# A change to a kernel

A Trainium2 kernel in raw Bass. Each change is traced through the code before it is run; then its result is given, and at the end why.

## The inputs

From the reference program:

~~~python
kernel_name = 'mk_vit_tower_cls_d1_tok_img256_r4_d1f86f'
~~~

The reference program's inputs, by name, type and shape:

~~~text
x: float32 [64, 64, 64, 1]
cls_tok: float32 [1, 1, 64]
L0_tok_p_w: float32 [3, 32]
L0_tok_p_b: float32 [32]
L0_tok_fw1: float32 [4, 32, 32, 12, 12, 2]
L0_tok_fw2: float32 [4, 32, 32, 12, 12, 2]
L0_tok_w_w: float32 [4, 32, 32]
L0_tok_w_b: float32 [4, 32]
L0_tok_bn_g: float32 [4, 32]
L0_tok_bn_b: float32 [4, 32]
L0_tok_q_w: float32 [32, 1]
L0_tok_q_b: float32 [1]
L0_attn_kln_weight: float32 [8, 1, 8]
L0_attn_kln_bias: float32 [8, 1, 8]
L0_attn_vln_weight: float32 [8, 1, 8]
L0_attn_vln_bias: float32 [8, 1, 8]
L0_ffn_router_w: float32 [8, 64]
L0_ffn_w1: float32 [8, 64, 64]
L0_ffn_b1: float32 [8, 64]
L0_ffn_w2: float32 [8, 64, 64]
L0_ffn_b2: float32 [8, 64]
~~~

## The kernel

This version passes the check below. Parts that the changes do not touch are left out, as marked.

~~~python
import numpy as np
import concourse.bass as bass
from concourse import mybir
from contextlib import ExitStack
BATCH, SIDE, CHANNELS, LAYERS = 64, 64, 32, 4
KX_HALF, KY = 12, 12
KX = 2 * KX_HALF
KYH = KY // 2
POSITIONS = SIDE * SIDE
SAMPLES = BATCH * POSITIONS
# ... lines 11 to 16 stand in the diff
HEADS, HEAD_DIM = 8, 8
DIM = HEADS * HEAD_DIM
# ... lines 19 to 24 left out
def transform_tables():
    kx = np.concatenate([np.arange(KX_HALF), [-KX_HALF], -np.arange(1, KX_HALF)]).astype(np.float64)
    ky = np.arange(KY, dtype=np.float64)
# ... lines 28 to 30 left out
    for half in range(2):
# ... lines 32 to 35 left out
    fyt = np.zeros((QUAD, 32, 2, 32))
    for half in range(2):
# ... lines 38 to 46 left out
    ang = 2 * np.pi * np.outer(kx, pos) / SIDE
    ix = np.zeros((2, KX, 2, SIDE))
# ... lines 49 to 55 stand in the diff
    iy = np.zeros((2, 64, 2, SIDE))
    for x in range(2):
        rows = np.stack([weight * np.cos(ang), -weight * np.sin(ang)], axis=1).reshape(2 * KY, SIDE)
# ... lines 59 to 61 left out
def shape_tables():
# ... lines 63 to 65 left out
    p = np.arange(128)
# ... lines 67 to 73 stand in the diff
    sign = np.zeros((128, 1), np.float32)
# ... lines 75 to 83 left out
def tower_kernel(nc, images, p_rows, p_cols, mode_w, conv_w, conv_t, layer_cols, q_cols, cls_tok, head_rows,
# ... lines 85 to 92 left out
    dram = lambda name, shape: nc.dram_tensor(name, shape, fp32, kind="Internal").ap()
    maps_d = dram("maps", [PASSES, QUADS, 128, POSITIONS])
# ... lines 95 to 98 left out
    tok_d = dram("token_maps", [BATCH, 8, 512])
    ctx = ExitStack()
    with ctx:
        def sem(name):
# ... lines 103 to 114 stand in the diff
        A_MODES = 0
        A_RING = A_MODES + BATCH * KY * KX_HALF
        A_OUT = A_RING + RING * 768
        A_P = A_OUT + 2 * POSITIONS
        A_G = A_P + POSITIONS
# ... lines 120 to 123 left out
        half = lambda tile, h: tile[:, 2048 * h:2048 * h + 2048]
# ... lines 125 to 129 left out
        modes_run = view(A_MODES, BATCH * 144).rearrange("p (b t n) -> p b t n", t=2, n=72)
        ring = [view(A_RING + 768 * i, 768).rearrange("p (k n) -> p k n", k=KX_HALF) for i in range(RING)]
        xhalf = [view(A_G + 2048 * s, 2048) for s in range(2)]
        gtile = [t.rearrange("p (x n) -> p x n", x=16) for t in xhalf]
# ... lines 134 to 137 left out
        img = view(A_P, POSITIONS)
        first_map = view(A_OUT, POSITIONS)
# ... lines 140 to 149 stand in the diff
        g_last = view(A_RING + 3328, 1024).rearrange("p (x b) -> p x b", x=16)
        lines = view(A_RING, 2048)
        stream = [*buf_b, *buf_a, view(A_MODES, POSITIONS), view(A_MODES + POSITIONS, POSITIONS)]
        top = [A_SMALL]
        def take(n):
            top[0] += n
            return view(top[0] - n, n)
        fy = take(192).rearrange("p (h n) -> p h n", h=2)
        fx = take(48)
        fyt = take(64).rearrange("p (h n) -> p h n", h=2)
        fx2 = take(192).rearrange("p (r n) -> p r n", r=2)
        ix = take(128)
        iy = take(128)
        MASKS = 128 + 128 + 32 + 64 + 8 + 32 + 3 + 64
        masks = take(MASKS)
        ident, average, image_of = masks[:, 0:128], masks[:, 128:256], masks[:, 256:288]
        head_mask, falling, split_rows = masks[:, 288:352], masks[:, 352:360], masks[:, 360:392]
        sign, real, ones, line = masks[:, 392:393], masks[:, 393:394], masks[:, 394:395], masks[:, 395:459]
        conv_all = take(128 * (LAYERS + 1))
        wbd = [conv_all[:, 128 * l:128 * l + 128] for l in range(LAYERS)]
# ... lines 170 to 175 left out
        p0c, prc = take(32), take(32)
        sums_x2 = take(64)
# ... lines 178 to 183 left out
        cols2 = take(2)
        (x2_sum, m_sum, pair_sum, zero_sum, r1, r2, r3, mean, var, root, inv, t2, t4, qp, q4, qbias, eps_col,
# ... lines 186 to 192 stand in the diff
        top[0] += 4 * SLOTS + 3 * SLOTS * HEADS
        assert top[0] <= ARENA, top[0]
        layer_in = sem("layer_in")
        tables_in, late_in, zeroed, grids_in = sem("tables_in"), sem("late_in"), sem("zeroed"), sem("grids_in")
# ... lines 197 to 207 stand in the diff
        x2_full, x2_ev = sem("x2_full"), sem("x2_ev")
        mix_st, kx_in = sems("mix_st"), sems("kx_in")
        ix_full, ix_ev, ix_st, ix_head = sem("ix_full"), sems("ix_ev"), sems("ix_st"), sem("ix_head")
        cols_ready, cols_full, var_ready, root_ready = (sem("cols_ready"), sem("cols_full"), sem("var_ready"),
                                                        sem("root_ready"))
        norm_ready = sem("norm_ready")
# ... lines 214 to 221 stand in the diff
        z_ready = sem("z_ready")
        pm_full, pm_ev, pm_st = sem("pm_full"), sem("pm_ev"), sem("pm_st")
        kl_in, xl_full, xl_ev, xl_st, gl_in = sem("kl_in"), sem("xl_full"), sem("xl_ev"), sem("xl_st"), sem("gl_in")
        stream_in, fin_full = sems("stream_in", 6), sem("fin_full")
        bank_full, bank_ev, line_st = sem("bank_full"), sem("bank_ev"), sem("line_st")
        vchain = sem("vchain")
        COLS = SLOTS * DIM
        MAPS = (BATCH // 2) * DIM
        TCOLS = SLOTS * 128
        as_slots = lambda t: t.rearrange("p (s d) -> p s d", d=DIM)
        as_heads = lambda t: t.rearrange("p (g d) -> p g d", d=HEAD_DIM)
        top[0] = A_P
        h0, n1, dev, sq, kk, vk, hsum = (take(COLS) for _ in range(7))
# ... lines 235 to 280 left out
        GROUPS = ((0, 8), (8, 8))
        tok_st = sems("tok_st", len(GROUPS))
# ... lines 283 to 304 left out
                sp.dma_start(b2[8 * i:8 * i + 8], b2_rows).then_inc(tok_in, 16)
# ... lines 306 to 314 stand in the diff
                sp.wait_ge(out_ready, i + 1)
# ... lines 316 to 529 left out
        def vector_chain(dve, links):
            def link(ins):
                links[0] += 1
                ins.then_inc(vchain, 1)
# ... lines 534 to 540 stand in the diff
                vector_first_norms(dve, link, a, n, 2 * i + 1)
            dve.wait_ge(fin_full, QUADS)
# ... lines 543 to 658 left out
        UP = (*range(QUADS),)
        DOWN = (14, 15, 12, 13, 8, 9, 10, 11, 4, 5, 6, 7, 0, 1, 2, 3)
        BACK = (2, 3, 0, 1, *range(4, QUADS))
        ORDER = (UP, DOWN, BACK)
        KEPT = 2
        MOVED = (QUADS - KEPT) // 2
        def h_in(l, i):
            return (buf_a, buf_b)[l % 2][i % 2]
        def h_out(l, i):
            return (buf_b, buf_a)[l % 2][i % 2]
        def mixed(l, p):
# ... lines 670 to 688 stand in the diff
            return QUADS // 2 * l + q // 2
        def mode_of(l, ky):
            return KY * l + ky
        def mix_order(l):
# ... lines 693 to 701 left out
# ... lines 702 to 711 stand in the diff
            for dst, src in ((img[0:BATCH, :], images), (fy.rearrange("p h n -> p (h n)"), fy_d), (fx, fx_d),
                             (masks, masks_d), (p0, p_rows[0:1, :].broadcast_to([128, 32]))):
# ... lines 714 to 717 left out
# ... lines 718 to 742 stand in the diff
# ... lines 743 to 761 left out
            def store_inverse(l, ky):
                for g in range(2):
                    sp.wait_ge(ix_ev[g], mode_of(l, ky) + 1)
                if ky < KY - 1:
# ... lines 766 to 772 stand in the diff
                      .then_inc(ld[i % 2][h], 16)
# ... lines 774 to 779 left out
            def mix(l):
# ... lines 781 to 792 left out
                store_columns(KY - 1, *((HEAD, 2048) if head(l)[0] == 0 else (0, 2048 - HEAD)), ix_st[1])
                sp.wait_ge(ix_st[1], 16 * KYH * (l + 1))
# ... lines 795 to 807 stand in the diff
            for l in range(PASSES):
# ... lines 809 to 811 left out
            CONSUMED = [*FIRST, *range(QUADS - 2)]
# ... lines 813 to 821 stand in the diff
# ... lines 822 to 825 left out
            for k in range(6, QUADS):
                sp.wait_ge(fin_full, k - 5)
# ... lines 828 to 835 stand in the diff
# ... lines 836 to 840 left out
        def _(pool):
# ... lines 842 to 844 left out
            def negate(l, ky):
                pool.wait_ge(w_in[ky % RING], 16 * (KY // RING * l + ky // RING + 1))
# ... lines 847 to 852 stand in the diff
                    pool.dma_start(wbd[l][32 * j:32 * j + 32, 32 * j:32 * j + 32], conv_w[l]).then_inc(layer_in, 16)
# ... lines 854 to 867 left out
            for j in range(QUAD):
# ... lines 869 to 876 stand in the diff
                negate(0, ky)
            def place(l, batch):
# ... lines 879 to 881 left out
                for t in range(2):
                    for j in range(2):
                        for r in range(2):
# ... lines 885 to 893 stand in the diff
# ... lines 894 to 931 left out
        def _(act):
# ... lines 933 to 954 left out
# ... lines 955 to 967 stand in the diff
                return last_modes[:, ky].rearrange("p (h k b) -> p h k b", h=2, b=BATCH)
            def mix(l):
                for what, n in mix_order(l):
                    if what == "mix":
# ... lines 972 to 977 left out
                        src = ps[:, 2 * (n % 2):2 * (n % 2) + 2, 0:384]
                        nc.scalar.copy(mixed_target(l, n), src.rearrange("p h (k b) -> p h k b", b=BATCH))\
                            .then_inc(mix_ev, 1)
# ... lines 981 to 1014 stand in the diff
                    act.wait_ge(modes_st[batch % 2], 256 * staged(l, batch))
# ... lines 1016 to 1036 stand in the diff
            act.wait_ge(pm_full, 2)
            nc.scalar.copy(packed[0:64, 2048:2560], ps[0:64, 4, :]).then_inc(pm_ev, 1)
# ... lines 1039 to 1046 stand in the diff
                    .then_inc(bank_ev, 1)
# ... lines 1048 to 1051 left out
        def _(pe):
# ... lines 1053 to 1131 left out
            def mix(l):
# ... lines 1133 to 1135 left out
                    pe.wait_ge(gam_read, 1)
# ... lines 1137 to 1143 stand in the diff
                        mode_products(l, n)
                    elif what == "inverse":
# ... lines 1146 to 1216 stand in the diff
            def x_transform(l, q, b):
                pe.wait_ge(y_turned, 2 * quad_of(l, q) + 2)
                for y in range(3 * b, 3 * b + 3):
                    for r in range(2):
# ... lines 1221 to 1245 stand in the diff
            nc.tensor.matmul(ps[:, 7, 0:1], shift[LAYERS - 1].broadcast_to([128, 128]), q4, start=True, stop=True)\
# ... lines 1247 to 1260 left out
            for k, q in enumerate(CONSUMED):
                if k >= 2:
                    pe.wait_ge(stream_in[k % 6], 16 * ((k - 2) // 6 + 1 if k % 6 >= 2 else k // 6))
# ... lines 1264 to 1270 stand in the diff
                    pe.wait_ge(kl_in, 64)
                    pe.wait_ge(pm_ev, 2)
                    for b in range(2):
                        last = nc.tensor.matmul(ps[:, 5 + b, 0:384], ix[0:48, :], kx_last[0:48, 384 * b:384 * b + 384],
# ... lines 1275 to 1292 stand in the diff
            links = [0]
            def link(ins):
                links[0] += 1
                ins.then_inc(vchain, 1)
                dve.wait_ge(vchain, links[0])
# ... lines 1298 to 1309 left out
            nc.vector.transpose(first_map.rearrange("p (h c x) -> p x h c", h=2, x=SIDE),
                                img.rearrange("p (x h y) -> p x h y", h=2, x=SIDE)).then_inc(img_turned, 1)
            exp3 = expand.rearrange("p (b c) -> p b c", c=CHANNELS)
# ... lines 1313 to 1319 stand in the diff
                dve.wait_ge(part_full, h + 1)
# ... lines 1321 to 1351 left out
            nc.vector.tensor_copy(gam_all, ps[:, 2, 0:6]).then_inc(gam_read, 1)
# ... lines 1353 to 1367 stand in the diff
            link(tt(f1, ag, s_xg, ALU.mult))
# ... lines 1369 to 1439 left out
            def mix(l):
# ... lines 1441 to 1448 stand in the diff
# ... lines 1449 to 1452 left out
                    else:
# ... lines 1454 to 1473 stand in the diff
# ... lines 1474 to 1485 left out
            nc.vector.tensor_copy(f1, ps[:, 6, 0:1]).then_inc(q_read, 1)
# ... lines 1487 to 1493 stand in the diff
          "router_t", "w1_t", "b1_cols", "w2_rows", "b2_rows", "fy", "fx", "fyt", "fx2", "ix", "iy", "grids", "masks",
# ... lines 1495 to 1509 left out
    fy, fx, fyt, fx2, ix, iy = transform_tables()
# ... lines 1511 to 1533 left out
~~~

## The check

Each version is built for the chip and then run in the instruction-level simulator with its race detector on. The run must end, and the outputs must be finite and agree with the reference within bounds. A version can fail by a data race, a semaphore race, a deadlock, NaN or inf, wrong values, a read of memory that it has not written, or a refusal by the build. The simulator fills memory that was never written with NaN and refuses most reads of bytes that still belong to an earlier tile.

## Change 1, to the kernel above

~~~diff
--- before.py
+++ after.py
@@ -11,6 +11,7 @@
 QUAD = 4
 QUADS = BATCH // QUAD
 FEATURE_ROWS = 3
+FEATURED = 28
 PASSES = LAYERS - 1
 RING = 6
 BN_EPS = 1e-5
@@ -49,7 +50,7 @@
     ix[0, :, 0], ix[1, :, 0] = np.cos(ang), -np.sin(ang)
     ix[0, :, 1], ix[1, :, 1] = np.sin(ang), np.cos(ang)
     ix2 = np.zeros((128, 128))
-    ix = ix.reshape(48, 2, SIDE // 4, 2, 2).transpose(0, 3, 2, 1, 4)
+    ix = ix.reshape(48, 2, 2, SIDE // 4, 2).transpose(0, 2, 3, 1, 4)
     ix2[0:48] = ix2[64:112] = (ix / SIDE).reshape(48, 128)
     ang = 2 * np.pi * np.outer(ky, pos) / SIDE
     weight = np.where(ky == 0, 1.0, 2.0)[:, None] / SIDE
@@ -67,7 +68,7 @@
     ident = np.eye(128, dtype=np.float32)
     average = (p[:, None] % 32 == p[None, :] % 32).astype(np.float32) / QUAD
     image_of = (p[:, None] // 32 == np.arange(32)[None, :]).astype(np.float32)
-    split_rows = (p[:, None] % 64 == np.arange(32)[None, :]).astype(np.float32)
+    split_rows = ((p[:, None] % 32 == np.arange(32)[None, :]) & (np.arange(32) < FEATURED)[None, :]).astype(np.float32)
     head = np.arange(64) // HEAD_DIM
     heads = (head[:, None] == head[None, :]).astype(np.float32) / np.float32(TOKENS)
     heads = np.concatenate([heads, heads])
@@ -103,12 +104,10 @@
             return ctx.enter_context(nc.semaphore(name))
         def sems(name, n=2):
             return [sem(f"{name}{i}") for i in range(n)]
-        SMALL_R = 2560
-        ARENA = 53032 - 2 * POSITIONS - SMALL_R
+        ARENA = 53032 - 2 * POSITIONS
         with nc.sbuf_tensor("inputs", [128, 2 * POSITIONS], fp32) as inputs:
             pass
         inputs_r = ctx.enter_context(nc.sbuf_tensor("inputs_r", [128, 2 * POSITIONS], fp32r))
-        small_r = ctx.enter_context(nc.sbuf_tensor("small_r", [128, SMALL_R], fp32r))
         arena = ctx.enter_context(nc.sbuf_tensor("arena", [128, ARENA], fp32))
         ps = ctx.enter_context(nc.psum_tensor("ps", [128, 8, 512], fp32))
         view = lambda at, n: arena[:, at:at + n]
@@ -140,10 +139,10 @@
         part = view(A_OUT + POSITIONS, 48 * CHANNELS).rearrange("p (k c) -> p k c", c=CHANNELS)
         spect = view(A_G, 576)
         expand = view(A_G + 576, BATCH * CHANNELS)
-        expconv = view(A_G + 576 + BATCH * CHANNELS, BATCH // 2 * CHANNELS)
         first_stage = [view(at, 8 * 576).rearrange("p (q n) -> p q n", q=8) for at in (A_STAGE, A_OUT)]
-        feats = [inputs_r[:, u * POSITIONS:(u + 1) * POSITIONS] for u in range(2)]
-        exphigh, explow = small_r[:, 0:1024], small_r[:, 1024:2048]
+        FEATS = -(-BATCH // FEATURED)
+        all_feats = inputs[:, POSITIONS:POSITIONS + 1024 * FEATS]
+        feats = [all_feats[:, 1024 * u:1024 * u + 1024] for u in range(FEATS)]
         packed = view(A_RING, 2560)
         kx_last = view(A_RING + 2560, 768)
         x_last = view(A_RING, 768)
@@ -186,7 +185,8 @@
          skip_sum, square_sum, unused, f1, f2, f3, f4) = (take(1) for _ in range(24))
         scale = [take(1) for _ in range(LAYERS)]
         shift = [take(1) for _ in range(LAYERS)]
-        placed = take(124)
+        placed = take(94)
+        expconv = take(FEATURED * CHANNELS)
         mode_q = take(32)
         hrows = take(256)
         SCRATCH = top[0]
@@ -197,11 +197,10 @@
         img_turned, part_full, spect_full = sem("img_turned"), sem("part_full"), sem("spect_full")
         part_a, part_v, spect_a, spect_v = sem("part_a"), sem("part_v"), sem("spect_a"), sem("spect_v")
         exp_ready, prt_ready, prod_full, conv_exp = sem("exp_ready"), sem("prt_ready"), sem("prod_full"), sem("conv_exp")
-        exp_high, exp_low = sem("exp_high"), sem("exp_low")
         squared, gam_ready, gam_full, gam_read = sem("squared"), sem("gam_ready"), sem("gam_full"), sem("gam_read")
         spread_full_0, spread_ev_0 = sem("first_full"), sems("first_ev")
         first_st = sem("first_st")
-        f_in, f_high, f_low = sems("f_in"), sem("f_high"), sem("f_low")
+        feats_zero, f_in = sem("feats_zero"), sems("f_in", FEATS)
         modes_st = sems("modes_st")
         w_in, signed = sems("w_in", RING), sem("signed")
         mix_full, mix_ev, mix_sq = sem("mix_full"), sem("mix_ev"), sem("mix_sq")
@@ -214,8 +213,7 @@
         ld = [sems("ld_a"), sems("ld_b")]
         g_in = sems("g_in")
         map_st = sems("map_st")
-        turn_done = sem("turn_done")
-        a_full, a_free = sems("a_full"), sems("a_free")
+        a_full, a_free = sems("a_full", 3), sems("a_free", 3)
         h_turned, y_full, y_turned = sem("h_turned"), sem("y_full"), sem("y_turned")
         xs_full, xs_ev = sem("xs_full"), sem("xs_ev")
         q_ready, q_full, q_read = sem("q_ready"), sem("q_full"), sem("q_read")
@@ -306,9 +304,11 @@
         def group_load(sp, c):
             quad, n = GROUPS[c]
             for e in range(2):
-                sp.dma_start(as_slots(h0)[64 * e:64 * e + 64, 2 * quad:2 * (quad + n), :],
-                             tok_d[QUAD * quad + e:QUAD * (quad + n):2].rearrange("s r (u y) -> (r u) s y", y=DIM))\
-                  .then_inc(tok_st[c], 16)
+                for j in range(2):
+                    at = BATCH // 2 * j + 2 * quad + e
+                    sp.dma_start(as_slots(h0)[64 * e:64 * e + 64, 2 * quad + j:2 * (quad + n):2, :],
+                                 tok_d[at:at + 2 * n - 1:2].rearrange("s r (u y) -> (r u) s y", y=DIM))\
+                      .then_inc(tok_st[c], 16)
         def sync_tokens(sp):
             o = as_slots(dev)
             for i in range(2):
@@ -534,7 +534,7 @@
                 dve.wait_ge(vchain, links[0])
             for i, (a, n) in enumerate(NORMED):
                 if i:
-                    dve.wait_ge(tok_st[i - 1], 32)
+                    dve.wait_ge(tok_st[i - 1], 64)
                 else:
                     dve.wait_ge(cls_in, 16)
                     dve.wait_ge(late_in, 16 * LATE_TABLES)
@@ -670,19 +670,28 @@
             return bounce(l)[:, 1536 * (p % 2):1536 * (p % 2) + 1536]
         def kxin(l, p):
             return bounce(l)[:, 3072 + 2048 * (p % 2):5120 + 2048 * (p % 2)]
-        SETS = {}
-        order = []
+        UNITS = {}
         for q in range(QUADS + 1):
-            for h in range(2):
-                if q < QUADS:
-                    order.append(("out", q, h))
-                if q:
-                    order.append(("next", q - 1, h))
-        for i, key in enumerate(order):
-            SETS[key] = i
-        PER_PASS = len(order)
-        def set_of(l, kind, q, h):
-            return PER_PASS * l + SETS[kind, q, h]
+            if q:
+                for p in range(2):
+                    UNITS["next", q - 1, 0, p] = len(UNITS)
+            if q < QUADS:
+                for h, p in ((0, 1), (0, 0), (1, 0), (1, 1)):
+                    UNITS["out", q, h, p] = len(UNITS)
+            if q:
+                for p in range(2):
+                    UNITS["next", q - 1, 1, p] = len(UNITS)
+        PER_PASS = len(UNITS)
+        SLOTS_A = 3
+        def slot_of(l, kind, q, h, p):
+            n = PER_PASS * l + UNITS[kind, q, h, p]
+            return n % SLOTS_A, n // SLOTS_A + 1
+        def slot_count(l, s):
+            return (PER_PASS * l - s + SLOTS_A - 1) // SLOTS_A
+        def wait_free(eng, l, kind, q, h):
+            for p in range(2):
+                s, n = slot_of(l, kind, q, h, p)
+                eng.wait_ge(a_free[s], n)
         def quad_of(l, q):
             return QUADS * l + q
         def slot_use(l, q):
@@ -702,10 +711,19 @@
             return steps
         def staged(l, batch):
             return (1 if batch % 2 == 0 else 0) + 2 * l + batch // 2
-        TURNS = (((0, 0), (1, 1)), ((0, 2), (1, 3)), ((0, 1), (1, 0)), ((0, 3), (1, 2)))
+        def per_map(l):
+            return 128 if l == 0 else 32
+        def stores(l, n):
+            return sum(MOVED * per_map(i) for i in range(l)) + n * per_map(l)
+        def loads(l, n):
+            return 16 * n if l == 1 else 16 * MOVED + 64 * n
         def inverse_evac(copy, ky, g):
-            return copy(xhalf[ky % 2].rearrange("p (g b h o) -> p g h b o", g=2, h=2, o=16)[:, g],
-                        ps[:, 6:8, :].rearrange("p h (o b) -> p h b o", o=16))
+            dst = xhalf[ky % 2].rearrange("p (q j s h o) -> p j h q s o", j=2, s=2, h=2, o=16)[:, g]
+            src = ps[:, 6:8, :].rearrange("p h (o q s) -> p h q s o", o=16, s=2)
+            for h in range(2):
+                last = copy(dst[:, h], src[:, h])
+            return last
+        BANKS = (0, 2, 1, 3)
         block = ctx.enter_context(nc.Block())
         @block.sync
         def _(sp):
@@ -718,25 +736,24 @@
             for row in (BATCH, 96):
                 sp.dma_start(img[row:row + FEATURE_ROWS, :], grids_d).then_inc(grids_in, 16)
             sp.dma_start(prow[BATCH:BATCH + FEATURE_ROWS, :], p_rows[1:4, :]).then_inc(grids_in, 16)
-            def features(u):
-                for row in (0, 64):
-                    sp.dma_start(img[row:row + 32, :], images[32 * u:32 * u + 32, :]).then_inc(f_in[u], 16)
-            sp.wait_ge(img_turned, 1)
-            sp.wait_ge(gam_ready, 1)
-            sp.wait_ge(squared, 1)
-            features(0)
-            sp.dma_start(img[32:32 + FEATURE_ROWS, :], grids_d).then_inc(f_in[0], 16)
+            sp.wait_ge(feats_zero, 1)
+            for u in range(FEATS):
+                n = min(FEATURED, BATCH - FEATURED * u)
+                for r in range(4):
+                    quarter = slice(1024 * r, 1024 * r + 1024)
+                    sp.dma_start(feats[u][32 * r:32 * r + n], images[FEATURED * u:FEATURED * u + n, quarter])\
+                      .then_inc(f_in[u], 16)
+                    sp.dma_start(feats[u][32 * r + FEATURED:32 * r + FEATURED + FEATURE_ROWS], grids_d[:, quarter])\
+                      .then_inc(f_in[u], 16)
             for s in range(2):
                 sp.wait_ge(spread_ev_0[s], 8)
             for j in range(QUAD):
                 for r in range(2):
                     for m in range(2):
                         at = 144 * (2 * r + m)
-                        dst = modes_run[64 * m + 32 * r:64 * m + 32 * r + 32, 32:64]\
-                            .rearrange("p (q j) t n -> p j q (t n)", j=QUAD)[:, j]
+                        b = BATCH // 2 * (j // 2) + 16 + j % 2
+                        dst = modes_run[64 * m + 32 * r:64 * m + 32 * r + 32, b:b + 15:2].rearrange("p q t n -> p q (t n)")
                         sp.dma_start(dst, first_stage[1][32 * j:32 * j + 32, :, at:at + 144]).then_inc(first_st, 16)
-            sp.wait_ge(f_low, 1)
-            features(1)
             HEAD = 4 * QUAD * CHANNELS
             def head(l):
                 at = ORDER[l][0] // 4 * HEAD
@@ -766,7 +783,23 @@
                     store_columns(ky, 0, 2048, ix_st[ky % 2])
                 else:
                     store_columns(ky, *head(l), ix_head)
+            def map_store(l, i, h):
+                for p in range(2):
+                    s, n = slot_of(l, "out", i, h, p)
+                    sp.wait_ge(a_free[s], n)
+                dst = maps_d[l, ORDER[l][i], :, 2048 * h:2048 * h + 2048]
+                if l == 0:
+                    blocks = dst.rearrange("(g c) (j n) -> j c g n", g=4, j=QUAD)
+                    for j in range(QUAD):
+                        src = half(h_out(l, i), h)[32 * j:32 * j + 32].rearrange("c (g n) -> c g n", g=4)
+                        sp.dma_start(blocks[j], src).then_inc(map_st[i % 2], 16)
+                else:
+                    sp.dma_start(dst, half(h_out(l, i), h)).then_inc(map_st[i % 2], 16)
             def input_load(l, i, h):
+                if l == 1:
+                    sp.dma_start(half(h_in(l, i), h), maps_d[l - 1, ORDER[l][i], :, 2048 * h:2048 * h + 2048])\
+                      .then_inc(ld[i % 2][h], 16)
+                    return
                 src = maps_d[l - 1, ORDER[l][i]].rearrange("(j c) (h g n) -> h g c j n", j=QUAD, h=2, g=4)[h]
                 for g in range(4):
                     sp.dma_start(half(h_in(l, i), h)[32 * g:32 * g + 32].rearrange("c (j n) -> c j n", j=QUAD), src[g])\
@@ -795,13 +828,10 @@
                 g_load(l, 1)
             def layer_pass(l):
                 for s in range(2):
-                    sp.wait_ge(map_st[s], 32 * MOVED * l)
+                    sp.wait_ge(map_st[s], stores(l, 0))
                 for i in range(QUADS - KEPT):
                     for h in range(2):
-                        for pair in range(2):
-                            sp.wait_ge(a_free[pair], set_of(l, "out", i, h) + 1)
-                        sp.dma_start(maps_d[l, ORDER[l][i], :, 2048 * h:2048 * h + 2048], half(h_out(l, i), h))\
-                          .then_inc(map_st[i % 2], 16)
+                        map_store(l, i, h)
                         if l:
                             input_load(l, i + 2, h)
                     g_load(l, i + 2)
@@ -813,9 +843,9 @@
             def stream_load(k):
                 sp.dma_start(stream[k % 6], maps_d[PASSES - 1, CONSUMED[k]]).then_inc(stream_in[k % 6], 16)
             for s in range(2):
-                sp.wait_ge(map_st[s], 32 * MOVED * PASSES)
-            for pair in range(2):
-                sp.wait_ge(a_full[pair], PER_PASS * PASSES)
+                sp.wait_ge(map_st[s], stores(PASSES, 0))
+            for s in range(SLOTS_A):
+                sp.wait_ge(a_full[s], slot_count(PASSES, s))
             stream_load(2)
             stream_load(3)
             sp.wait_ge(x2_full, mode_of(LAYERS - 1, KY - 1) + 1)
@@ -828,8 +858,8 @@
                 stream_load(k)
             sp.wait_ge(fin_full, QUADS)
             sync_late_constants(sp)
-            for g in range(4):
-                sp.wait_ge(bank_ev, g + 1)
+            for i, g in enumerate(BANKS):
+                sp.wait_ge(bank_ev, i + 1)
                 for h in range(2):
                     sp.dma_start(tok_d[:, 2 * g + h, :], lines[64 * h:64 * h + 64, 512 * g:512 * g + 512])\
                       .then_inc(line_st, 16)
@@ -847,6 +877,8 @@
                 for m in range(2):
                     w = ring[ky % RING][64 * m + 32:64 * m + 64, :, 0:32]
                     nc.gpsimd.tensor_scalar(w, w, -1.0, None, ALU.mult).then_inc(signed, 1)
+            nc.gpsimd.memset(all_feats, 0.0).then_inc(feats_zero, 1)
+            pool.wait_ge(feats_zero, 1)
             pool.wait_ge(zeroed, 3)
             for l in range(LAYERS):
                 for j in range(QUAD):
@@ -869,8 +901,8 @@
                 for r in range(2):
                     for m in range(2):
                         at = 144 * (2 * r + m)
-                        dst = modes_run[64 * m + 32 * r:64 * m + 32 * r + 32, 0:32]\
-                            .rearrange("p (q j) t n -> p j q (t n)", j=QUAD)[:, j]
+                        b = BATCH // 2 * (j // 2) + j % 2
+                        dst = modes_run[64 * m + 32 * r:64 * m + 32 * r + 32, b:b + 15:2].rearrange("p q t n -> p q (t n)")
                         pool.dma_start(dst, first_stage[0][32 * j:32 * j + 32, :, at:at + 144])\
                             .then_inc(modes_st[0], 16)
             for ky in range(RING):
@@ -885,9 +917,8 @@
                             for m in range(2):
                                 src = stage[batch % 2][64 * t + 32 * j:64 * t + 32 * j + 32]\
                                     .rearrange("p q (s a n) -> p (q s) a n", s=2, n=72)[:, :, 2 * r + m, :]
-                                b = 16 * (ORDER[l][4 * batch] // 4)
-                                dst = modes_run[64 * m + 32 * r:64 * m + 32 * r + 32, b:b + 16, t]\
-                                    .rearrange("p (q j) n -> p j q n", j=2)[:, j]
+                                b = BATCH // 2 * j + 8 * (ORDER[l][4 * batch] // 4)
+                                dst = modes_run[64 * m + 32 * r:64 * m + 32 * r + 32, b:b + 8, t]
                                 pool.dma_start(dst, src).then_inc(modes_st[batch % 2], 16)
             for l in range(LAYERS):
                 for ky in range(KY):
@@ -955,13 +986,6 @@
             for q in range(0, QUADS, 2):
                 act.wait_ge(spread_full_0, q + 1)
                 first_evac(nc.scalar.copy, q).then_inc(spread_ev_0[0], 1)
-            def features_high(u):
-                act.wait_ge(f_in[u], 48 if u == 0 else 32)
-                act.wait_ge(squared, 1)
-                nc.scalar.copy(feats[u], img).then_inc(f_high, 1)
-            features_high(0)
-            act.wait_ge(conv_exp, 1)
-            nc.scalar.copy(exphigh, expconv).then_inc(exp_high, 1)
             def mixed_target(l, ky):
                 if l < PASSES:
                     return mixed(l, ky // 2).rearrange("p (h k e b) -> p e h k b", h=2, e=2, b=BATCH)[:, ky % 2]
@@ -981,34 +1005,26 @@
                         act.wait_ge(mix_ev, i + 1)
                         nc.scalar.activation(src, src, ACT.Square, accum_out=sums_oo[:, n:n + 1] if n else unused)\
                             .then_inc(mix_sq, 1)
-                        if l == 0 and n == 3:
-                            features_high(1)
                     elif what == "inverse":
                         for ky in (2 * n, 2 * n + 1):
-                            if l == 0 and ky == 0:
-                                act.wait_ge(exp_low, 1)
                             act.wait_ge(ix_full, 2 * mode_of(l, ky) + 1)
                             act.wait_ge(ix_st[ky % 2], 16 * (KYH * l + n))
                             inverse_evac(nc.scalar.copy, ky, 0).then_inc(ix_ev[0], 1)
                     elif what == "norm":
                         act.wait_ge(var_ready, l + 1)
                         nc.scalar.activation(root, var, ACT.Sqrt, bias=eps_col).then_inc(root_ready, 1)
-            def relu(l, q, h):
-                if q >= 2:
-                    act.wait_ge(map_st[q % 2], 32 * (MOVED * l + q // 2))
-                    act.wait_ge(h_turned, 2 * quad_of(l, q - 2) + 2)
-                for pair in range(2):
-                    act.wait_ge(a_full[pair], set_of(l, "out", q, h) + 1)
-                    nc.scalar.activation(half(h_out(l, q), h)[:, 1024 * pair:1024 * pair + 1024],
-                                         ps[:, 2 * pair:2 * pair + 2, :].rearrange("p b n -> p (b n)"), ACT.Relu,
-                                         bias=shift[l], scale=scale[l]).then_inc(a_free[pair], 1)
-            def square(l, q, h):
-                for pair in range(2):
-                    act.wait_ge(a_full[pair], set_of(l, "next", q, h) + 1)
-                    src = ps[:, 2 * pair:2 * pair + 2, :]
-                    i = 4 * q + 2 * h + pair
-                    nc.scalar.activation(src, src, ACT.Square, accum_out=sums_x2[:, i:i + 1])\
-                        .then_inc(a_free[pair], 1)
+            def relu(l, q, h, p):
+                s, n = slot_of(l, "out", q, h, p)
+                act.wait_ge(a_full[s], n)
+                nc.scalar.activation(half(h_out(l, q), h)[:, 1024 * p:1024 * p + 1024],
+                                     ps[:, 2 * s:2 * s + 2, :].rearrange("p b n -> p (b n)"), ACT.Relu,
+                                     bias=shift[l], scale=scale[l]).then_inc(a_free[s], 1)
+            def square(l, q, h, p):
+                s, n = slot_of(l, "next", q, h, p)
+                act.wait_ge(a_full[s], n)
+                src = ps[:, 2 * s:2 * s + 2, :]
+                i = 4 * q + 2 * h + p
+                nc.scalar.activation(src, src, ACT.Square, accum_out=sums_x2[:, i:i + 1]).then_inc(a_free[s], 1)
             def modes_evac(l, q, b):
                 batch = q // 4
                 if q % 4 == 0 and b == 0 and batch >= 2:
@@ -1016,21 +1032,27 @@
                 act.wait_ge(xs_full, 2 * quad_of(l, q) + b + 1)
                 nc.scalar.copy(stage[batch % 2][:, ORDER[l][q] % 4].rearrange("p (a y k) -> p y a k", a=8, y=KYH)
                                [:, 3 * b:3 * b + 3],
-                               ps[:, 4 + b, 0:288].rearrange("p (y a k) -> p y a k", y=3, a=8)).then_inc(xs_ev, 1)
+                               ps[:, 6 + b, 0:288].rearrange("p (y a k) -> p y a k", y=3, a=8)).then_inc(xs_ev, 1)
             for l in range(PASSES):
                 mix(l)
                 act.wait_ge(norm_ready, l + 1)
                 for q in range(QUADS + 1):
+                    if q:
+                        square(l, q - 1, 0, 0)
+                        square(l, q - 1, 0, 1)
                     if q < QUADS:
-                        relu(l, q, 0)
+                        if q >= 2:
+                            act.wait_ge(map_st[q % 2], stores(l, q // 2))
+                            act.wait_ge(h_turned, 2 * quad_of(l, q - 2) + 2)
+                        relu(l, q, 0, 1)
+                        relu(l, q, 0, 0)
+                        relu(l, q, 1, 0)
+                        relu(l, q, 1, 1)
                     if q:
-                        square(l, q - 1, 0)
-                    if q < QUADS:
-                        relu(l, q, 1)
-                    if q:
+                        square(l, q - 1, 1, 0)
                         modes_evac(l, q - 1, 0)
-                        square(l, q - 1, 1)
                         modes_evac(l, q - 1, 1)
+                        square(l, q - 1, 1, 1)
             mix(LAYERS - 1)
             act.wait_ge(pm_full, 1)
             nc.scalar.copy(packed[:, 0:2048], ps[:, 4:8, :].rearrange("p b n -> p (b n)")).then_inc(pm_ev, 1)
@@ -1039,8 +1061,8 @@
             act.wait_ge(xl_full, 1)
             act.wait_ge(pm_st, 16 * 6)
             nc.scalar.copy(x_last.rearrange("p (b n) -> p b n", b=2), ps[:, 5:7, 0:384]).then_inc(xl_ev, 1)
-            for g in range(4):
-                act.wait_ge(bank_full, g + 1)
+            for i, g in enumerate(BANKS):
+                act.wait_ge(bank_full, i + 1)
                 act.wait_ge(q_read, 2)
                 act.wait_ge(xl_st, 16)
                 nc.scalar.activation(lines[:, 512 * g:512 * g + 512], ps[:, g, :], ACT.Identity, bias=qbias)\
@@ -1137,7 +1159,8 @@
                 else:
                     for s in range(2):
                         pe.wait_ge(modes_st[s], 256 * (1 - s + 2 * l))
-                        pe.wait_ge(a_free[s], PER_PASS * l)
+                    for s in range(SLOTS_A):
+                        pe.wait_ge(a_free[s], slot_count(l, s))
                     pe.wait_ge(xs_ev, 2 * QUADS * l)
                 for what, n in mix_order(l):
                     if what == "mix":
@@ -1146,71 +1169,69 @@
                         inverse(l, n)
                     elif what == "sums":
                         sums(l)
-            def free_pair(l, kind, q, h, pair):
-                if SETS[kind, q, h]:
-                    pe.wait_ge(a_free[pair], set_of(l, kind, q, h))
+            def take_slot(l, kind, q, h, p):
+                s, n = slot_of(l, kind, q, h, p)
+                if UNITS[kind, q, h, p] >= SLOTS_A:
+                    pe.wait_ge(a_free[s], n - 1)
                 else:
                     pe.wait_ge(mix_sq, mode_of(l, KY - 1) + 1)
-            def blocks32(w, source, h, pair, last_one):
+                    if s == 2:
+                        pe.wait_ge(var_ready, l + 1)
+                return s
+            def blocks32(w, source, h, p, s, last_one):
                 for x in range(4):
-                    for r in (2 * pair, 2 * pair + 1):
-                        rows = slice(32 * r, 32 * r + 32)
+                    for i in range(2):
+                        rows = slice(64 * p + 32 * i, 64 * p + 32 * i + 32)
                         at = 2048 * h + 512 * x
-                        last = nc.tensor.matmul(ps[32 * x:32 * x + 32, r, :], w[rows, 32 * r:32 * r + 32],
-                                                source[rows, at:at + 512], start=True, stop=last_one)
+                        last = nc.tensor.matmul(ps[32 * x:32 * x + 32, 2 * s + i, :],
+                                                w[rows, 64 * p + 32 * i:64 * p + 32 * i + 32], source[rows, at:at + 512],
+                                                start=True, stop=last_one)
                 return last
-            def out_set(l, q, h):
-                s = q % 2
-                if l and q >= KEPT:
-                    pe.wait_ge(ld[s][h], 64 * (MOVED * (l - 1) + q // 2))
-                    for pair in range(2):
-                        free_pair(l, "out", q, h, pair)
-                        blocks32(wbd[l], h_in(l, q), h, pair, False)
-                elif l:
-                    for pair in range(2):
-                        free_pair(l, "out", q, h, pair)
-                        for g in (2 * pair, 2 * pair + 1):
-                            at = 2048 * h + 512 * g
-                            nc.tensor.matmul(ps[:, g, :], wbd[l], h_in(l, q)[:, at:at + 512], start=True, stop=False)
+            def skip(l, q, h, p):
+                s = take_slot(l, "out", q, h, p)
+                if l == 0:
+                    pe.wait_ge(conv_exp, 1)
+                    pe.wait_ge(f_in[QUAD * q // FEATURED], 16 * 8)
+                    for i in range(2):
+                        rows = slice(64 * p + 32 * i, 64 * p + 32 * i + 32)
+                        at = 128 * (q % (FEATURED // QUAD))
+                        nc.tensor.matmul(ps[:, 2 * s + i, :], expconv[rows, at:at + 128],
+                                         feats[QUAD * q // FEATURED][rows, 512 * h:512 * h + 512], start=True, stop=False)
+                elif q >= KEPT:
+                    pe.wait_ge(ld[q % 2][h], loads(l, q // 2))
+                    blocks32(wbd[l], h_in(l, q), h, p, s, False)
                 else:
-                    for pair in range(2):
-                        free_pair(l, "out", q, h, pair)
-                    if q in (0, 8) and h == 0:
-                        pe.wait_ge(exp_low, 1)
-                        pe.wait_ge(f_low, q // 8 + 1)
-                    for i, w in enumerate((exphigh, explow)):
-                        for g in range(4):
-                            at = 1024 * g + 512 * h
-                            nc.tensor.matmul(ps[:, g, :], w[:, 128 * (q % 8):128 * (q % 8) + 128],
-                                             feats[q // 8][:, at:at + 512], start=(i == 0), stop=False)
-                if h == 0:
-                    pe.wait_ge(g_in[s], 32 * (slot_use(l, q) + 1))
-                for i, turn in enumerate(TURNS):
-                    if i >= 2:
-                        pe.wait_ge(turn_done, 2 * (2 * quad_of(l, q) + h) + i - 1)
-                    for n in range(2):
-                        for half_x, b in turn:
-                            rows = slice(64 * half_x, 64 * half_x + 48)
-                            at = 256 * n + 128 * half_x
-                            last = nc.tensor.matmul(ps[:, b, at:at + 128], gtile[s][rows, 4 * b + 2 * h + n, :],
-                                                    iy[rows, :], start=False, stop=(i >= 2 and n == 1))
-                    last.then_inc(a_full[i - 2] if i >= 2 else turn_done, 1)
-            def next_set(l, q, h):
-                for pair in range(2):
-                    free_pair(l, "next", q, h, pair)
-                    blocks32(wbd[l + 1], h_out(l, q), h, pair, True).then_inc(a_full[pair], 1)
-            def y_transform(l, q, yh):
+                    for i in range(2):
+                        at = 2048 * h + 512 * (2 * p + i)
+                        nc.tensor.matmul(ps[:, 2 * s + i, :], wbd[l], h_in(l, q)[:, at:at + 512], start=True, stop=False)
+            def inverse_part(l, q, h, p, i):
+                s, n = slot_of(l, "out", q, h, p)
+                pe.wait_ge(g_in[q % 2], 32 * (slot_use(l, q) + 1))
+                rows = slice(64 * p, 64 * p + 4 * KY)
+                for k in range(4):
+                    last = nc.tensor.matmul(ps[:, 2 * s + i, 128 * k:128 * k + 128],
+                                            gtile[q % 2][rows, 8 * i + 4 * h + k, :], iy[rows, :], start=False,
+                                            stop=(k == 3))
+                if i:
+                    last.then_inc(a_full[s], 1)
+            def next_unit(l, q, h, p):
+                wait_free(pe, l, "out", q, h)
+                s = take_slot(l, "next", q, h, p)
+                blocks32(wbd[l + 1], h_out(l, q), h, p, s, True).then_inc(a_full[s], 1)
+            def y_transform(l, q, e, yh):
                 n = quad_of(l, q)
                 pe.wait_ge(h_turned, 2 * n + 2)
-                if n:
-                    pe.wait_ge(xs_ev, 2 * n)
-                    pe.wait_ge(y_turned, 2 * n)
+                if yh == 0:
+                    if e:
+                        pe.wait_ge(y_turned, 2 * n + 1)
+                    elif n:
+                        pe.wait_ge(xs_ev, 2 * n)
                 for x in range(4):
-                    for r in range(4):
-                        rows = slice(32 * r, 32 * r + 32)
+                    for i in range(2):
+                        rows = slice(64 * e + 32 * i, 64 * e + 32 * i + 32)
                         here = turned[rows, 2048 * yh:2048 * yh + 2048]
                         src = here.rearrange("p (h g n) -> p g h n", h=2, g=4)[:, x]
-                        last = nc.tensor.matmul(ps[32 * x:32 * x + 32, 4 + r, :], fyt[rows, yh, :], src,
+                        last = nc.tensor.matmul(ps[32 * x:32 * x + 32, 6 + i, :], fyt[rows, yh, :], src,
                                                 start=(yh == 0), stop=(yh == 1))
                 if yh:
                     last.then_inc(y_full, 1)
@@ -1221,25 +1242,45 @@
                         for t in range(2):
                             ky = 2 * y + t
                             at = 64 * (KY * r + ky)
-                            last = nc.tensor.matmul(ps[64 * t:64 * t + 64, 4 + b, 96 * (y - 3 * b):96 * (y - 3 * b) + 96],
+                            last = nc.tensor.matmul(ps[64 * t:64 * t + 64, 6 + b, 96 * (y - 3 * b):96 * (y - 3 * b) + 96],
                                                     spectra[:, at:at + 64], fx2[:, r, :], start=(r == 0),
                                                     stop=(r == 1))
                 last.then_inc(xs_full, 1)
             for l in range(PASSES):
                 mix(l)
                 for q in range(QUADS + 1):
-                    if q < QUADS:
-                        out_set(l, q, 0)
-                    if q:
-                        y_transform(l, q - 1, 0)
-                        next_set(l, q - 1, 0)
-                        y_transform(l, q - 1, 1)
-                    if q < QUADS:
-                        out_set(l, q, 1)
-                    if q:
+                    now, behind = q < QUADS, q > 0
+                    if behind:
+                        next_unit(l, q - 1, 0, 0)
+                        next_unit(l, q - 1, 0, 1)
+                        y_transform(l, q - 1, 0, 0)
+                        y_transform(l, q - 1, 0, 1)
+                    if now:
+                        skip(l, q, 0, 1)
+                        skip(l, q, 0, 0)
+                        inverse_part(l, q, 0, 1, 0)
+                        inverse_part(l, q, 0, 1, 1)
+                        skip(l, q, 1, 0)
+                    if behind:
+                        y_transform(l, q - 1, 1, 0)
+                    if now:
+                        inverse_part(l, q, 0, 0, 0)
+                    if behind:
+                        y_transform(l, q - 1, 1, 1)
+                    if now:
+                        inverse_part(l, q, 0, 0, 1)
+                        skip(l, q, 1, 1)
+                        inverse_part(l, q, 1, 0, 0)
+                        inverse_part(l, q, 1, 0, 1)
+                        inverse_part(l, q, 1, 1, 0)
+                    if behind:
+                        next_unit(l, q - 1, 1, 0)
+                    if now:
+                        inverse_part(l, q, 1, 1, 1)
+                    if behind:
                         x_transform(l, q - 1, 0)
-                        next_set(l, q - 1, 1)
                         x_transform(l, q - 1, 1)
+                        next_unit(l, q - 1, 1, 1)
             mix(LAYERS - 1)
             pe.wait_ge(q_ready, 2)
             nc.tensor.matmul(ps[:, 6, 0:1], wbd_t, qp, start=True, stop=True).then_inc(q_full, 1)
@@ -1264,7 +1305,7 @@
                 for g in range(4):
                     for h in range(2):
                         at = 2048 * h + 512 * g
-                        last = nc.tensor.matmul(ps[64 * h:64 * h + 64, g, :], placed[:, 60 - 4 * q:124 - 4 * q],
+                        last = nc.tensor.matmul(ps[64 * h:64 * h + 64, g, :], placed[:, 30 - 2 * q:94 - 2 * q],
                                                 stream[k % 6][:, at:at + 512], start=(k == 0), stop=False)
                 last.then_inc(fin_full, 1)
                 if k == 5:
@@ -1275,18 +1316,15 @@
                                                 start=True, stop=True)
                     last.then_inc(xl_full, 1)
             pe.wait_ge(gl_in, 16 * 8)
-            for i, turn in enumerate(TURNS):
-                if i >= 2:
-                    pe.wait_ge(turn_done, 4 * QUADS * PASSES + i - 1)
-                for n in range(2):
-                    for half_x, g in turn:
-                        rows = slice(64 * half_x, 64 * half_x + 48)
-                        at = 256 * n + 128 * half_x
-                        for h in range(2):
-                            last = nc.tensor.matmul(ps[64 * h:64 * h + 64, g, at:at + 128],
-                                                    g_last[rows, 4 * g + 2 * h + n, :], iy[rows, :], start=False,
-                                                    stop=(i >= 2 and n == 1))
-                last.then_inc(bank_full if i >= 2 else turn_done, 2 if i >= 2 else 1)
+            for i in range(2):
+                for k in range(4):
+                    for h in range(2):
+                        for p in range(2):
+                            rows = slice(64 * p, 64 * p + 4 * KY)
+                            last = nc.tensor.matmul(ps[64 * h:64 * h + 64, 2 * p + i, 128 * k:128 * k + 128],
+                                                    g_last[rows, 8 * i + 4 * h + k, :], iy[rows, :], start=False,
+                                                    stop=(k == 3))
+                last.then_inc(bank_full, 2)
             tensor_tokens(pe)
         @block.vector
         def _(dve):
@@ -1313,7 +1351,7 @@
             link(tt(exp3, ident[:, 0:BATCH].unsqueeze(2).broadcast_to([128, BATCH, CHANNELS]),
                     p0.unsqueeze(1).broadcast_to([128, BATCH, CHANNELS]), ALU.mult))
             tt(exp3, exp3, prow.unsqueeze(1).broadcast_to([128, BATCH, CHANNELS]), ALU.add).then_inc(exp_ready, 1)
-            for row in (32, 96):
+            for row in range(FEATURED, 128, 32):
                 last = nc.vector.tensor_copy(prt[0:32, row:row + FEATURE_ROWS], pcol[0:32, 1:4])
             last.then_inc(prt_ready, 1)
             for h in range(2):
@@ -1353,15 +1391,9 @@
             for q in range(1, QUADS, 2):
                 first_evac(q)
             expc3 = expconv.rearrange("p (b c) -> p b c", c=CHANNELS)
-            link(tt(expc3, split_rows.unsqueeze(2).broadcast_to([128, 32, CHANNELS]),
-                    p0c.unsqueeze(1).broadcast_to([128, 32, CHANNELS]), ALU.mult))
-            tt(expc3, expc3, prc.unsqueeze(1).broadcast_to([128, 32, CHANNELS]), ALU.add).then_inc(conv_exp, 1)
-            def features_low(u):
-                dve.wait_ge(f_high, u + 1)
-                tt(feats[u][64:128], img[64:128], feats[u][64:128].bitcast(fp32), ALU.subtract).then_inc(f_low, 1)
-            features_low(0)
-            dve.wait_ge(exp_high, 1)
-            tt(explow, expconv, exphigh.bitcast(fp32), ALU.subtract).then_inc(exp_low, 1)
+            link(tt(expc3, split_rows[:, 0:FEATURED].unsqueeze(2).broadcast_to([128, FEATURED, CHANNELS]),
+                    p0c.unsqueeze(1).broadcast_to([128, FEATURED, CHANNELS]), ALU.mult))
+            tt(expc3, expc3, prc.unsqueeze(1).broadcast_to([128, FEATURED, CHANNELS]), ALU.add).then_inc(conv_exp, 1)
             dve.wait_ge(gam_read, 1)
             s_xx, s_xg, s_xh = (gam_all[:, i:i + 1] for i in range(3))
             ax, ag, ah = (gam_all[:, 3 + i:4 + i] for i in range(3))
@@ -1441,8 +1473,6 @@
                 for what, n in mix_order(l):
                     if what == "mix":
                         mode_sums(l, n)
-                        if l == 0 and n == 3:
-                            features_low(1)
                     elif what == "inverse":
                         for ky in (2 * n, 2 * n + 1):
                             dve.wait_ge(ix_full, 2 * mode_of(l, ky) + 2)
@@ -1454,20 +1484,19 @@
                         norm(l)
             def turn_map(l, q, h):
                 n = quad_of(l, q)
-                for pair in range(2):
-                    dve.wait_ge(a_free[pair], set_of(l, "out", q, h) + 1)
+                wait_free(dve, l, "out", q, h)
                 if n:
-                    dve.wait_ge(y_full, n)
+                    dve.wait_ge(y_full, 2 * n)
                 src = half(h_out(l, q), h).rearrange("p (b u y) -> p b u y", u=2, y=32)
                 dst = turned.rearrange("p (u h b c) -> p h b u c", u=2, h=2, c=32)[:, h]
                 nc.vector.transpose(dst, src).then_inc(h_turned, 1)
             def turn_spectra(l, q):
                 n = quad_of(l, q)
-                dve.wait_ge(y_full, n + 1)
                 if n:
                     dve.wait_ge(xs_full, 2 * n)
                 for e in range(2):
-                    src = ps[:, 4 + e:8:2, :].rearrange("p s (x c) -> p c x s", c=32)
+                    dve.wait_ge(y_full, 2 * n + e + 1)
+                    src = ps[:, 6:8, :].rearrange("p s (x c) -> p c x s", c=32)
                     dst = spectra.rearrange("p (k e c) -> p e c k", e=2, c=32)[:, e]
                     nc.vector.transpose(dst, src).then_inc(y_turned, 1)
             for l in range(PASSES):
@@ -1487,7 +1516,9 @@
             dve.wait_ge(q_full, 2)
             tt(qbias, ps[:, 7, 0:1], qcols[:, 1:2], ALU.add).then_inc(q_read, 1)
             dve.wait_ge(q_read, 2)
-            ts(placed[:, 60:64], image_of[:, 0:4], f1, None, ALU.mult).then_inc(z_ready, 1)
+            for j in range(2):
+                last = ts(placed[:, 30 + 32 * j:32 + 32 * j], image_of[:, 2 * j:2 * j + 2], f1, None, ALU.mult)
+            last.then_inc(z_ready, 1)
             dve.wait_ge(pm_ev, 2)
             vector_chain(dve, links)
 INPUTS = ["images", "p_rows", "p_cols", "mode_w", "conv_w", "conv_t", "layer_cols", "q_cols", "cls_tok", "head_rows",
~~~

### Trace

1. Hunks in order.
- Tables: `ix` column order, `split_rows` modulo 32 and cut at 28.
- Memory: `small_r` goes, the arena grows by 2560, `feats` become three 1024-column tiles in `inputs`, `placed` is 94 wide, `expconv` moves.
- Semaphores: `exp_high`, `exp_low`, `f_high`, `f_low`, `turn_done` go; `feats_zero` and three `f_in` come; `a_full`/`a_free` become three each.
- Tokens: `group_load` has four DMAs, waited at 64.
- Units: `UNITS`, `slot_of`, `stores`, `loads`.
- `inverse_evac` is split over h; `modes_run` gets a new image order.
- SP: feature loads, `map_store`, direct layer-1 load. Pool: memset.
- ACT, PE, DVE: pass loops over three slots (banks 0-5); y/x work in banks 6-7; final banks in order 0,2,1,3.

2. Space. The permanent takes grow by 896-30 = 866 columns, while the arena grows by 2560. `inputs_r` plus arena is still 53032 columns, as the three allocations were. The `top[0] <= ARENA` assertion gains room.

3. Features. For u=0,1,2, n is 28, 28, 8. Each tile gets 4 image and 4 grid DMAs, 128 increments, matching `16 * 8`. Row 32r+31, and for u=2 rows 8..27, come from the memset. SP waits `feats_zero` before its DMAs and PE waits `f_in`, so zeroes are ordered before the reads. q=7 picks tile 1, column 0; q=15 picks tile 2, column 128. Row block r holds positions 1024r on, and `skip` puts block 2p+i in bank 2s+i. The 32-row operands start at 0/32/64/96, which is legal. `expconv` is guarded by `conv_exp`. `prt` columns 28, 60, 92, 124 match the grid rows. That `p0c` is filled on all 128 rows lies in left-out lines.

4. Removed waits. Does ACT overwrite `xhalf[0]` at A_G too early without `exp_low`? `expconv` has left A_G; `expand` and `spect` are read by PE before the inverse matmul whose `ix_full` ACT awaits. The image reload is gone, so the `img_turned`, `gam_ready` and `squared` waits on SP protect nothing it writes now.

5. Image order. `first_stage` puts (q,j) at 32(j//2)+2q+j%2. In the passes, `y_transform` takes rows 64e+32i, so the image is 2e+i, with i the bank and e the 32-partition half after the x transform. `place` writes 32j+8B+(2q+s), with j=e and s=i: the same map. `inverse_evac` reads (q s) in group j and writes (q j s), which restores image 4q+2j+s. Sizes: 16·2·2·2·16 = 2048. Each copy has three free dims. Only the second copy increments, on an engine described as strict FIFO.

6. Inverse geometry. New `ix` columns are (xh, 16, ri, xl), so row half p, index 8i+4h+k means x = 32p+16i+8h+2k+xl. The position offset is 2048p+1024i+512h+128k: bank quarter 2p+i, column 128k, as written. Does a bank see two separate row tiles in flight? The Trainium skill's PSUM page warns that different row tiles must not write one bank together. A unit p uses rows 64p..64p+63 only, or all 128 rows, and the next owner waits `a_free`; within a unit the 32-row skip matmuls and the 64-row inverse matmuls differ in tiling mode, and the page's collision is between row tiles of one tiling mode. That is why dropping `turn_done` holds up. The final loop has rows 64p into banks 2p+i likewise.

7. Slots. Units 0..3 are out; then each q from 1 to 15 adds eight and q=16 adds four, 128 per pass. `slot_count(1,s)` gives 43, 43, 42, exact for 128 units. In a steady iteration starting at unit k: out(0,1) is k+2, out(1,1) is k+5 and needs k+2 freed; its last inverse part was issued before `skip(l, q, 1, 1)`. next(1,0), k+6, needs k+3, already full. next(1,1), k+7, needs k+4, already full. The next iteration's k+8 needs k+5, full. ACT's order is squares 0,0 and 0,1; relus 01,00,10,11; square 1,0; both evacuations; square 1,1. Its unit order equals UNITS, and `x_transform` precedes the last next unit on PE. No cycle between PE and ACT.

8. Pass entry. Units 0..2 wait for `mix_sq`, and slot 2 (banks 4-5) also for `var_ready`. At l=1 the first unit takes slot 2, and the same test on s covers it. The bank of `sums` is left out; its reader is DVE, whose variance follows.

9. Banks 6-7. y e=0 waits `xs_ev` 2n; e=1 waits `y_turned` 2n+1; x waits 2n+2. `turn_spectra` waits `y_full` 2n+e+1, two per quad. Now `turn_map` of the next quad needs `y_full` 2n, so y e=1 done, which needs the preceding `turn_spectra` e=0. Does DVE issue `turn_map(q,0)` before `turn_spectra(q-1)`? The loop body is left out. If maps are turned, then spectra, per quad, no cycle forms; the other order would hang. This stays open.

10. Maps. `map_store` at l=0 writes (g c)(j n) in four DMAs, 128 increments per map; later maps give 32. `stores(1,0)` = 896 = 7·128. Layer 1 loads directly, rows g, columns j, what `blocks32` consumes. Layer 2 uses the four rearranged loads; `loads(2,1)` = 112+64 = 176, right. The input buffer is overwritten only after both `a_free` waits. Relu of q waits seven stores at q=14, and the squares of q-2 precede it on ACT, so PE has finished reading.

11. Tail. `placed` columns 30,31,62,63 with slice 30-2q land at 2q and 32+2q, the slot order; q=15 starts at 0. `group_load` row 32j+2Q+e goes to slot 2Q+j, the old image 4Q+2j+e; the largest stop is 49+15 = 64. Four DMAs give 64. `bank_full` reaches 2 with banks 0 and 2 finished, matching `BANKS`. SP awaits all `a_full` counts before streaming.

12. Weighing. No fault is found in the printed lines. The riskiest new dependence is the shared banks 6-7 between e=0 and e=1, closed for data by `pe.wait_ge(y_turned, 2 * n + 1)`; what remains is the unprinted DVE loop order, a hang if interleaved. The forecast is a pass.

Verdict before the run: it passes the check (chance of passing: 77 in 100).

### Result

The version passed the check.

## Why change 1 passed

A near version failed with a data race:

~~~text
RaceCondition: Serialization hazard (Pool instruction with Q7 core 2 writing SBUF partitions 32-47 then Pool instruction with Q7 core 0 writing SBUF partitions 32-47): the earlier instruction is Pool instruction #5 and engine Pool is only synchronized with Pool instructions through #4 when the current instruction issues; two Q7 cores both reading, or both writing, the same 16 SBUF partitions at the same time can corrupt data and hang the Pool engine (seen on trn2 hardware). Make the Pool engine wait for the earlier instruction's completion before it issues the current one.
Earlier instruction:
[cut]
~~~

From that version to this one:

~~~diff
--- before.py
+++ after.py
@@ -879,4 +879,5 @@
                     nc.gpsimd.tensor_scalar(w, w, -1.0, None, ALU.mult).then_inc(signed, 1)
             nc.gpsimd.memset(all_feats, 0.0).then_inc(feats_zero, 1)
+            pool.wait_ge(feats_zero, 1)
             pool.wait_ge(zeroed, 3)
             for l in range(LAYERS):
~~~

The easy place to break was Pool's new `nc.gpsimd.memset(all_feats, 0.0)`. The settled rule is that Q7 cores are counted from an operand's start partition. In this 128-partition write, core 2 therefore has partitions 32-47.

`negate` works on `ring[ky % RING][64 * m + 32:64 * m + 64, :, 0:32]`. With m = 0 that operand starts at 32, so core 0 has the same partitions. The bytes differ, but the message's rule forbids two cores writing the same 16 partitions at once. The Trainium skill's GPSIMD page adds that consecutive Pool instructions are no barrier between cores.

`pool.wait_ge(feats_zero, 1)` directly after the memset closes this, because Pool stops until the memset completes. The near version lacks only that line. Its message has Pool synchronized through #4 while #5, core 2 writing 32-47, is outstanding when core 0 writes 32-47. The cut message does not name the pair. The added wait counts only the memset's increment, so the earlier instruction is the memset; the later one is likely the first `negate(0, ky)` with m = 0. SP's `sp.wait_ge(feats_zero, 1)` does not hold Pool, and the printed Pool lines between show no other wait on the memset.

The trace in hindsight. The forecast was right. But the real risk was never examined: step 1 lists only "Pool: memset", and step 3 uses `feats_zero` solely to order the zeroes before SP's DMAs and PE's reads. The memset's Pool neighbours and the Q7 split went unchecked, so the named riskiest dependence in step 12, banks 6-7, was not the near version's fault. Recounts of 866 columns, 128 increments, counts 43, 43, 42, thresholds 896 and 176, and stop 64 all hold. Steps 3, 8 and 9 leaned on left-out lines (`p0c`, the bank of `sums`, the DVE loop). The pass settles the step 9 hang doubt for the simulator. Step 6's claim about 32-row and 64-row tiles agrees with the page's words on one tiling mode and with the simulator pass; this kernel was not run on a chip.

To carry over. When a full-height Pool compute instruction is added before Pool instructions whose operands start at another partition, map each to its Q7 cores and find a Pool wait on the first one's completion, even if the bytes are disjoint and another engine already waits.
